# A change to a kernel

A Trainium2 kernel in raw Bass. Each change is traced through the code before it is run; then its result is given, and at the end why.

## The inputs

The reference program's inputs, by name, type and shape:

~~~text
L0_attn_a_x: float32 [8, 512, 128]
L0_attn_a_time_maa_x: float32 [128]
L0_attn_a_time_maa_w: float32 [128]
L0_attn_a_time_maa_k: float32 [128]
L0_attn_a_time_maa_v: float32 [128]
L0_attn_a_time_maa_r: float32 [128]
L0_attn_a_time_maa_g: float32 [128]
L0_attn_a_time_maa_w1: float32 [128, 160]
L0_attn_a_time_maa_w2: float32 [5, 32, 128]
L0_attn_a_time_decay: float32 [128]
L0_attn_a_time_decay_w1: float32 [128, 64]
L0_attn_a_time_decay_w2: float32 [64, 128]
L0_attn_a_time_faaaa: float32 [16, 8]
L0_attn_a_W_r: float32 [128, 128]
L0_attn_a_W_k: float32 [128, 128]
L0_attn_a_W_v: float32 [128, 128]
L0_attn_a_W_g: float32 [128, 128]
L0_attn_a_W_o: float32 [128, 128]
L0_attn_a_ln_gamma: float32 [128]
L0_attn_a_ln_beta: float32 [128]
L0_attn_b_Wq: float32 [128, 128]
L0_attn_b_Wk: float32 [128, 128]
L0_attn_b_Wv: float32 [128, 128]
L0_attn_b_Wo: float32 [128, 128]
L0_attn_b_Wqp: float32 [128, 128]
L0_attn_b_Wkp: float32 [128, 128]
L0_attn_b_lambda_raw: float32 [16]
L0_ffn_router_w: float32 [8, 128]
L0_ffn_w1: float32 [8, 256, 128]
L0_ffn_w2: float32 [8, 128, 256]
~~~

## The kernel

This version passes the check below. Parts that the changes do not touch are left out, as marked.

~~~python
from contextlib import ExitStack
import numpy as np
import concourse.bass as bass
from concourse import mybir
ALU = mybir.AluOpType
ACT = mybir.ActivationFunctionType
F32 = mybir.dt.float32
F32R = mybir.dt.float32r
BF16 = mybir.dt.bfloat16
AX_X = mybir.AxisListType.X
P = 128
NB = 8
T = 512
TC = T // P
NT = NB * TC
C = 128
H = 16
HD = C // H
NE = 8
# ... lines 20 to 28 left out
def constants():
# ... lines 30 to 32 left out
    for half in range(2):
        sel[rows, 32 * half + 16 * half + head_of_channel] = 1.0
# ... lines 35 to 78 left out
class Loaded:
# ... lines 80 to 86 left out
    def wait(self, engine):
        engine.wait_ge(self.landed, self.full)
class Rows:
    def __init__(self, nc, ctx):
        def sb(name, shape):
            return ctx.enter_context(nc.sbuf_tensor(name, shape, F32))
        self.x, self.ident = sb("x_rows", [P, NT * C]), sb("identity", [P, P])
        self.minus_half, self.codes = sb("minus_half", [P, TC]), sb("expert_codes", [P, TC * NE])
        self.loaded = ctx.enter_context(nc.semaphore("loaded"))
        self.rest_loaded = ctx.enter_context(nc.semaphore("rest_loaded"))
        self.started = ctx.enter_context(nc.semaphore("started"))
def load(nc, aps, rows, mixing, experts, attention):
    EARLY = 2 * T
    x, ident, codes, sel = rows.x, rows.ident, rows.codes, aps["selections"]
    with nc.Block() as block:
        @block.sync
        def _(sp):
            sp.dma_start(x[:, 0:EARLY], aps["x"][:, 0:EARLY]).then_inc(rows.loaded, 16)
            sp.dma_start(ident[:], aps["ident"]).then_inc(rows.loaded, 16)
# ... lines 106 to 112 left out
        def _(v):
            v.wait_ge(rows.loaded, 32)
# ... lines 115 to 118 left out
def wait_apart(engine, semaphore, value, passed):
    engine.wait_ge(semaphore, value)
    engine.sem_inc(passed, 1)
class Steps:
    def __init__(self, engine, order, call, each):
        self.engine, self.order, self.start, self.each, self.n = engine, order, call * each, each, 0
    def __call__(self, instruction):
        self.n += 1
        instruction.then_inc(self.order, 1)
        self.engine.wait_ge(self.order, self.start + self.n)
# ... lines 129 to 176 left out
def rwkv_phase(nc, x, ident, minus_half, rest_loaded, started, loads):
# ... lines 178 to 183 left out
    with ExitStack() as ctx:
        def sb(name, shape, dt=F32):
            return ctx.enter_context(nc.sbuf_tensor(f"rwkv_{name}", shape, dt))
        def ps(name, shape=(P, T), dt=F32):
            return ctx.enter_context(nc.psum_tensor(f"rwkv_{name}", list(shape), dt))
        def sem(name):
            return ctx.enter_context(nc.semaphore(f"rwkv_{name}"))
# ... lines 191 to 261 left out
        def _(pe):
# ... lines 263 to 286 left out
            def term(b, s, f, first):
# ... lines 288 to 291 left out
                rows = slice(0, 32) if f == 4 else slice(0, P)
# ... lines 293 to 311 left out
            def spread_v(b, s, n, first):
# ... lines 313 to 317 left out
                rows = slice(0, HALF) if j < 4 else slice(HALF, P)
# ... lines 319 to 321 left out
            def sum_k(b, half, first):
                pe.wait_ge(rs_ready, b * J + 4 * half + 4)
                if half == 0 and not first:
                    pe.wait_ge(y_order, (b - 1) * STEPS + SCALED)
                for q in range(4):
                    last = mm(ps_y[32 * q:32 * q + 32, :], sel[:, 32 * half:32 * half + 32],
                              rs[:, 4 * half + q, :], start=(half == 0), stop=False)
# ... lines 329 to 396 left out
        def _(act):
            fn = nc.scalar.activation
            loads.wait(act)
            def wait(semaphore, value):
                act.wait_ge(semaphore, value)
# ... lines 402 to 569 left out
                        if not first:
                            v.wait_ge(s_done, b * 4 - 3)
                        stt(ruk[:], recept[:, s, :], col[:, U:U + 1], key[:, s, :], ALU.mult,
                            ALU.mult).then_inc(ruk_ready, 1)
                    scan(b, s, n, first)
                    if not first and n < 2:
                        tail(b - 1, 1 - s, n)
                    if not last:
                        front(b + 1, 1 - s, n)
                    if not first and n >= 2:
                        tail(b - 1, 1 - s, n)
                    if n == 4 and not (late or last):
                        norm.statistics(v, b + 2, negative=True)
            norm.on_vector(v, 1, (turned, 1))
            for slot in range(J):
                front(0, 0, slot, first=True)
            v.wait_ge(rest_loaded, 32)
            chunk(0, 0, first=True)
            with v.Fori(0, NB // 2 - 2) as i:
                chunk(i * 2 + 1, 1)
                chunk(i * 2 + 2, 0)
            chunk(NB - 3, 1)
            chunk(NB - 2, 0, late=True)
            chunk(NB - 1, 1, last=True)
            for slot in range(J):
                tail(NB - 1, 1, slot)
def attention_stage(nc, x, ident, minus_half, started, loads):
    UH, FR, ROWS = H // 2, 24, 96
    PIECES, TILES = 20, 22
    SLOTS = range(PIECES)
    SCALE = HD ** -0.5
    PLACE = {0: (0, 4 * P), 1: (4 * P, 3 * P), 3: (7 * P, P), 2: (8 * P, 2 * P)}
# ... lines 602 to 608 stand in the diff
    for b in range(NB):
        order += [("M0b", b)]
        order += [("A0", b + 2)] if b + 2 < NB else []
        order += [("E1", b - 1)] if b else []
        order += [("M1a", b)]
        order += [("FT", b - 1), ("FW", b - 1)] if b else []
        order += [("M1b", b)]
        order += [("A1", b + 2)] if b + 2 < NB else []
        order += [("E0", b)]
        order += [("M0a", b + 1)] if b < LAST else []
    order += [("E1", LAST), ("FT", LAST), ("FW", LAST)]
    TURN = {use: n for n, use in enumerate(order)}
    MAXIMA = []
    for half in range(2):
        h = 4 * half
        MAXIMA += [(0, h, 4), (1, h, 2), (1, h + 2, 2)]
        MAXIMA += [(t, h + n, 1) for n in range(4) for t in (2, 3)]
    def maxima_at(k):
        return [k] if k < 8 else [8, 9] if k == 8 else [k + 1] if k < 18 else [19, 20] if k == 18 else [21]
    with ExitStack() as ctx:
        def sb(name, shape, dt=F32):
            return ctx.enter_context(nc.sbuf_tensor(f"attn_{name}", shape, dt))
        def ps(name, shape, dt=F32):
            return ctx.enter_context(nc.psum_tensor(f"attn_{name}", list(shape), dt))
        def sem(name):
            return ctx.enter_context(nc.semaphore(f"attn_{name}"))
        w, mean_head, mask_f32, col = loads.tiles
        W_Q, W_K, W_QP, W_KP, W_V, W_O = (n * P for n in range(6))
        LAMBDA, ONE, EPS, QUARTER = (slice(n, n + 1) for n in (0, 2, 3, 4))
        scratch = [nc.dram_tensor(f"attn_kept{b}", (2, 6, HD, H, T), F32, kind="Internal").ap() for b in range(NB)]
        value_kept = [nc.dram_tensor(f"attn_values{b}", (P, FULL), F32, kind="Internal").ap() for b in range(NB)]
        norm = Norm(nc, sb, sem, x, minus_half, started)
# ... lines 641 to 644 left out
        value = [sb(f"value{s}", [P, 7, T]) for s in range(2)]
        parts = [sb(f"parts{s}", [P, 6, T], F32R) for s in range(2)]
# ... lines 647 to 653 left out
        neg_max = [sb(f"neg_max{half}", [4 * TC, 2, P], F32R) for half in range(2)]
# ... lines 655 to 659 left out
        early = [flat_early[0][:, 0:FULL], flat_early[1][:, 0:FULL], flat_probs[:, 0:FULL], flat_probs[:, FULL:2 * FULL],
                 flat_ones[:, 0:FULL]]
        early = [tile.rearrange("p (n t) -> p n t", t=T) for tile in early]
        xT = [flat_probs[:, 2 * FULL + s * T:2 * FULL + (s + 1) * T] for s in range(2)]
        ps_p, ps_q = ps("ps_p", [P, 2, T]), ps("ps_q", [P, 2, T])
        ps_t, ps_v = ps("ps_t", [P, T]), ps("ps_v", [P, T])
        ps_o, ps_f = ps("ps_o", [P, T]), ps("ps_f", [P, T])
        ps_g, ps_h = [ps_p[:, 0, :], ps_p[:, 1, :], ps_t[:]], [ps_q[:, 0, :], ps_q[:, 1, :], ps_v[:]]
        prepared, zeroed, filled = sem("prepared"), sem("zeroed"), sem("filled")
        LAMBDA_READY, COLUMNS_READY, CAST = 1, 2, 3
        turned, xT_ready = sem("turned"), sem("xT_ready")
        phase_done, qk_done, v_done = sem("phase_done"), sem("qk_done"), sem("v_done")
        tanh_done, size_done, cos_done = sem("tanh_done"), sem("size_done"), sem("cos_done")
        q_copied, v_copied = sem("q_copied"), sem("v_copied")
        stored = {b: sem(f"stored{b}") for b in range(3, NB)}
        loaded = [sem(f"loaded{n}") for n in range(2)]
        def by_side(name):
            return [sem(f"{name}{s}") for s in range(2)]
        soft_step, softplus_ready, amp_step = by_side("soft_step"), by_side("softplus_ready"), by_side("amp_step")
        SIZE, EXP, LOG, SQUARE, INVERSE, SOFT_STEPS = 1, 2, 3, 4, 5, 5
        AMP_STEPS = 3
        high_ready, low_ready, kept = by_side("high_ready"), by_side("low_ready"), by_side("kept")
        stacked = [[sem(f"stacked{q}{half}") for half in range(2)] for q in range(2)]
        v_ready = sem("v_ready")
        f_done, f_free = sem("f_done"), sem("f_free")
        maxima_ready, neg_high, neg_low = sem("maxima_ready"), sem("neg_high"), sem("neg_low")
        neg_max_landed = [sem("neg_max_landed0"), sem("neg_max_landed1")]
        g_done, g_free = sem("g_done"), sem("g_free")
        h_done, exp_done = sem("h_done"), sem("exp_done")
        masked = sem("masked")
        av_done, o_ready = sem("av_done"), sem("o_ready")
        inv_ready = sem("inv_ready")
        def home(b):
            return value[b % 2] if b < 3 else early[b - 3]
        def values_of(b):
            return o_rows[:] if b == 0 else home(b)[:, 6, :]
# ... lines 696 to 702 stand in the diff
            def store(b):
# ... lines 704 to 718 stand in the diff
                sp.dma_start(stack[0][q][0:2 * FR, heads, :].bitcast(F32), queries[0:2 * FR]).then_inc(stacked[q][half], 16)
                sp.dma_start(stack[0][q][2 * FR:3 * FR, heads, :].bitcast(F32),
                             queries[0:FR]).then_inc(stacked[q][half], 16)
                sp.dma_start(stack[1][q][0:FR, heads, :].bitcast(F32), keys[0:FR]).then_inc(stacked[q][half], 16)
                sp.dma_start(stack[1][q][FR:3 * FR, heads, :].bitcast(F32), keys[0:2 * FR]).then_inc(stacked[q][half], 16)
# ... lines 724 to 730 stand in the diff
                sp.wait_ge(filled, s + 1)
# ... lines 732 to 764 stand in the diff
            def use(name, b):
                if TURN[name, b]:
                    pe.wait_ge(f_free, TURN[name, b])
            def turn(n):
                pe.wait_ge(norm.normed, n + 1)
                if n >= 1:
                    pe.wait_ge(xT_ready, n)
                for t in range(TC):
                    last = nc.tensor.transpose(ps_t[:, t * P:(t + 1) * P], norm.xn[:, t * P:(t + 1) * P], ident[:])
                last.then_inc(turned, 1)
            def phases(n):
                pe.wait_ge(xT_ready, n + 1)
                if n >= 1:
                    pe.wait_ge(tanh_done, n)
                for s, at in enumerate((W_QP, W_KP)):
                    last = mm(ps_p[:, s, :], w[:, at:at + P], xT[n % 2], start=True, stop=True)
                last.then_inc(phase_done, 1)
            def queries_and_keys(n):
                if n >= 1:
                    pe.wait_ge(q_copied, n)
                for s, at in enumerate((W_Q, W_K)):
                    last = mm(ps_q[:, s, :], w[:, at:at + P], xT[n % 2], start=True, stop=True)
                last.then_inc(qk_done, 1)
            def values(n):
                if n >= 1:
                    pe.wait_ge(v_copied, n)
                for t in range(TC):
                    last = mm(ps_v[:, t * P:(t + 1) * P], xT[n % 2][:, t * P:(t + 1) * P], w[:, W_V:W_V + P],
                              start=True, stop=True)
                last.then_inc(v_done, 1)
            def mean(name, b):
# ... lines 796 to 799 left out
            def scores_for_maximum(u, m):
                b, q = u // 2, u % 2
                part = m % 11
                if part == 0:
                    pe.wait_ge(stacked[q][m // 11], (b + 1) * STACK)
# ... lines 805 to 817 left out
                if part == 0:
# ... lines 819 to 823 left out
                elif part <= 2:
                    i = part - 1
# ... lines 826 to 833 left out
                else:
                    free(m)
                    score(m, 0, start=True, stop=False)
                    if part % 2 == 0:
                        close(m - 1, 0).then_inc(g_done, 1)
                        close(m, 0).then_inc(g_done, 1)
            def turn_maxima(name, b, u):
                half = int(name.endswith("b"))
                pe.wait_ge(g_free, u * TILES + 11 * half + 11)
                use(name, b)
                nc.tensor.transpose(ps_f[0:4 * TC, 0:P],
                                    maxima[:, u % 2, 4 * half:4 * half + 4, :].rearrange("p h t -> p (h t)"),
                                    ident[:]).then_inc(f_done, 1)
            def scores(b, q, k):
                u = b * 2 + q
                n = u * PIECES + k
                if k % 10 == 0:
                    pe.wait_ge(neg_max_landed[k // 10], (u + 1) * 32)
# ... lines 852 to 867 left out
            def weigh_values(b, g, j):
                if j == 0 and g % 2 == 0:
                    pe.wait_ge(v_ready, b + 1)
# ... lines 871 to 895 left out
                              start=True, stop=True)
                last.then_inc(f_done, 1)
            def between(b, q, k):
                g, at = 2 * q + k // 10, k % 10
                if at in (3, 5) and (b or g):
                    for j in ((0, 1) if at == 3 else (2, 3)):
                        weigh_values(b - (g == 0), (g - 1) % 4, j)
                if at == 2:
                    if g == 0:
                        turn_maxima("M0b", b, 2 * b)
                    elif g == 1:
                        turn_maxima("M1a", b, 2 * b + 1)
                    elif g == 2:
                        turn_maxima("M1b", b, 2 * b + 1)
                    elif b < LAST:
                        turn_maxima("M0a", b + 1, 2 * b + 2)
                if g == 1 and at == 5 and b:
                    turn_normalised(b - 1)
                if g == 1 and at == 8 and b:
                    project(b - 1)
                if g == 0 and at == 5 and b + 2 < NB:
                    mean("A0", b + 2)
                if g == 2 and at == 5 and b + 2 < NB:
                    mean("A1", b + 2)
                if at == 8 and g == 0 and b:
                    turn_output("E1", b - 1)
                if at == 9 and g == 2:
                    turn_output("E0", b)
            loads.wait(pe)
            pe.wait_ge(prepared, COLUMNS_READY)
            turn(0)
            for n in range(NB):
# ... lines 928 to 934 stand in the diff
                values(n)
                if n + 2 < NB:
                    turn(n + 2)
            pe.wait_ge(prepared, CAST)
            pe.wait_ge(tanh_done, NB)
            for m in range(TILES):
                scores_for_maximum(0, m)
                if m == 14:
                    turn_maxima("M0a", 0, 0)
                if m == 18:
                    mean("A0", 1)
                if m == 20:
                    mean("A1", 1)
            pe.wait_ge(q_copied, NB)
            pe.wait_ge(v_copied, NB)
            for b in range(NB):
                for q in range(2):
                    for k in SLOTS:
                        scores(b, q, k)
                        if b * 2 + q + 1 < 2 * NB:
                            for m in maxima_at(k):
                                scores_for_maximum(b * 2 + q + 1, m)
                        between(b, q, k)
            for j in range(TC):
                weigh_values(LAST, 3, j)
            turn_output("E1", LAST)
            turn_normalised(LAST)
            project(LAST)
        @block.scalar
        def _(act):
            fn = nc.scalar.activation
            def turned_copy(n):
# ... lines 967 to 970 left out
            def phase(n):
                act.wait_ge(phase_done, n + 1)
                if FIRST[n] == 2:
                    for s in range(2):
                        act.wait_ge(low_ready[s], 3)
# ... lines 976 to 982 left out
                sine, cosine = (sides(home(FIRST[n]))[:, :, x, :] for x in (2, 1))
                fn(sine, sine, ACT.Sin, scale=PI)
                fn(cosine, cosine, ACT.Sin, scale=-PI, bias=col[:, QUARTER]).then_inc(cos_done, 1)
            def size(b, s):
                if b < 3:
                    act.wait_ge(q_copied, TURN_OF[b] + 1)
                else:
                    wait_loaded(act, b)
                if b >= 1:
                    act.wait_ge(amp_step[s], b * AMP_STEPS - 2)
                fn(soft[:, s, :], value[b % 2][:, 3 * s, :], ACT.Abs).then_inc(soft_step[s], 1)
            def exponential_of_size(b, s):
                act.wait_ge(soft_step[s], b * SOFT_STEPS + SIZE)
                fn(soft[:, s, :], soft[:, s, :], ACT.Exp, scale=-1.0).then_inc(soft_step[s], 1)
            def log_of_sum(b, s):
                act.wait_ge(soft_step[s], b * SOFT_STEPS + EXP)
                fn(soft[:, s, :], soft[:, s, :], ACT.Ln, bias=col[:, ONE]).then_inc(soft_step[s], 1)
            def squares(b, s):
                act.wait_ge(softplus_ready[s], b + 1)
                fn(soft[:, s, :], amp[:, s, :], ACT.Square).then_inc(soft_step[s], 1)
            def log_of_mean(b, s):
                act.wait_ge(f_done, TURN[f"A{s}", b] + 1)
                fn(soft[:, s, :], ps_f[:], ACT.Ln, bias=col[:, EPS]).then_inc(f_free, 1)
            def inverse(b, s):
                act.wait_ge(f_free, TURN[f"A{s}", b] + 1)
                fn(soft[:, s, :], soft[:, s, :], ACT.Exp, scale=-0.5).then_inc(soft_step[s], 1)
            def high(b, s, part):
                if part:
                    act.wait_ge(amp_step[s], b * AMP_STEPS + 1 + part)
                elif b < 3:
                    act.wait_ge(q_copied, TURN_OF[b] + 1)
# ... lines 1014 to 1020 stand in the diff
                g = 2 * q + k // 10
                if k % 10 == 0 and b * 4 + g >= 2:
                    act.wait_ge(av_done, b * 4 + g - 1)
                act.wait_ge(h_done, n + 1)
                out, h = probs[:, g % 2], (k // 5 * 2 + k % 5 // 2) % 4
                if k % 5 in (0, 2):
                    fn(out[:, h, 0:4 * P], ps_h[n % 3], ACT.Exp, scale=SCALE).then_inc(exp_done, 1)
                elif k % 5 in (1, 3):
                    fn(out[:, h, 4 * P:8 * P], ps_h[n % 3], ACT.Exp, scale=SCALE).then_inc(exp_done, 1)
                else:
                    h = k // 5 * 2 % 4
                    fn(out[:, h:h + 2, 8 * P:10 * P], ps_h[n % 3].rearrange("p (h n) -> p h n", h=2),
                       ACT.Exp, scale=SCALE).then_inc(exp_done, 1)
            def take_output(b, q):
                act.wait_ge(av_done, b * 4 + 2 * q + 2)
                if b or q:
                    act.wait_ge(f_done, TURN["E0", b] + 1 if q else TURN["E1", b - 1] + 1)
                fn(o_rows[:], ps_o[:], ACT.Copy).then_inc(o_ready, 1)
            def take_maxima(name, b, u):
                half = int(name.endswith("b"))
                act.wait_ge(f_done, TURN[name, b] + 1)
                if u:
                    act.wait_ge(neg_max_landed[half], u * 32)
                fn(neg_max[half][:, 0, :], ps_f[0:4 * TC, 0:P], ACT.Copy, scale=-1.0).then_inc(neg_high, 1)
            def send_maxima(u, half):
                act.wait_ge(neg_low, 2 * u + half + 1)
                for part in range(2):
                    act.dma_start(stack[0][u % 2][ROWS + part:ROWS + part + 1, 4 * half:4 * half + 4, :].bitcast(F32),
                                  neg_max[half][:, part, :].bitcast(F32)).then_inc(neg_max_landed[half], 16)
            def turned_output(b):
                act.wait_ge(f_done, TURN["FT", b] + 1)
                fn(oT, ps_f[:], ACT.Copy).then_inc(f_free, 1)
            def features(b, k):
# ... lines 1054 to 1067 left out
                if k == 9:
                    high(b, 0, 0)
# ... lines 1070 to 1073 left out
                if k == 14:
                    high(b, 0, 1)
                if k == 16:
                    high(b, 0, 2)
                if k == 18:
                    squares(b, 1)
                if k == 20:
                    high(b, 1, 0)
# ... lines 1082 to 1085 left out
                if k == 34:
                    high(b, 1, 1)
                if k == 36:
                    high(b, 1, 2)
            def between(b, q, k):
                g, at = 2 * q + k // 10, k % 10
                if at == 3:
# ... lines 1093 to 1097 left out
                        take_maxima("M1b", b, 2 * b + 1)
                    elif b < LAST:
                        take_maxima("M0a", b + 1, 2 * b + 2)
                if at == 5:
                    if g == 0:
                        send_maxima(2 * b, 1)
                    elif g < 3:
                        send_maxima(2 * b + 1, g - 1)
                    elif b < LAST:
                        send_maxima(2 * b + 2, 0)
                if g == 1 and at == 6 and b:
                    turned_output(b - 1)
                if at == 6 and g == 0 and b:
                    take_output(b - 1, 1)
                if at == 6 and g == 2:
                    take_output(b, 0)
                if b + 2 < NB:
                    features(b + 2, 20 * q + k)
                if b + 3 < NB:
                    features(b + 3, 20 * q + k - 40)
                if b == 0 and q == 0 and k in (0, 1):
                    for part in range(3):
                        high(1, k, part)
            loads.wait(act)
            nc.scalar.preload_act_table_set("silu_and_others")
            fn(col[:, 1:2], col[:, 0:1], ACT.Tanh).then_inc(prepared, 1)
            act.wait_ge(prepared, COLUMNS_READY)
            turned_copy(0)
            for n in range(NB):
                if 1 < n + 1 < NB:
                    turned_copy(n + 1)
                phase(n)
# ... lines 1130 to 1142 stand in the diff
                        exponential_of_size(0, s)
                        log_of_sum(0, s)
                    for s in range(2):
                        squares(0, s)
                    for s in range(2):
                        log_of_mean(0, s)
                        inverse(0, s)
                    nc.scalar.preload_act_table_set("silu_and_others")
            nc.scalar.preload_act_table_set("natural_log_exp_and_others")
            for s in range(2):
                size(1, s)
                exponential_of_size(1, s)
                log_of_sum(1, s)
            for s in range(2):
                squares(1, s)
            take_maxima("M0a", 0, 0)
            send_maxima(0, 0)
            for s in range(2):
                log_of_mean(1, s)
                inverse(1, s)
            for k in range(-8, 0):
                features(2, k)
            for b in (5, 6):
                act.wait_ge(stored[b], 16)
            for b in range(NB):
                for q in range(2):
                    for k in SLOTS:
                        exponentials(b, q, k)
                        between(b, q, k)
            take_output(LAST, 1)
            turned_output(LAST)
        @block.gpsimd
        def _(pool):
            def place_values(b):
                if b >= 2:
                    pool.wait_ge(av_done, 4 * (b - 1))
                if b >= 3:
                    wait_loaded(pool, b)
                else:
                    pool.wait_ge(v_copied, TURN_OF[b] + 1)
                to = v_ones[:, b % 2].rearrange("p t (q h) c -> p (t q) h c", q=2)
                source = (values_of(0) if b == 0 else value[b % 2][:, 6, :]).rearrange("p (n h d) -> p n h d", h=UH, d=HD)
                nc.gpsimd.tensor_copy(to[:, :, 0:4, 0:HD], source[:, :, 0:4, :])
                nc.gpsimd.tensor_copy(to[:, :, 4:8, 16:16 + HD], source[:, :, 4:8, :]).then_inc(v_ready, 1)
            def zero_above(b, g):
                pool.wait_ge(exp_done, (b * 4 + g + 1) * 10)
                for j in range(TC):
                    at = PLACE[j][0]
                    tile = probs[:, g % 2, :, at:at + P]
                    nc.gpsimd.affine_select(out=tile, in_=tile, compare_op=ALU.is_ge, fill=0.0, base=0,
                                            pattern=[[0, 4], [1, P]], channel_multiplier=-1).then_inc(masked, 1)
            for s in range(2):
                nc.gpsimd.memset(parts[s][:, 0, :].bitcast(F32), float(s)).then_inc(filled, 1)
            norm.on_pool(pool, 0)
            norm.on_pool(pool, 1)
            def fill(s):
                pool.wait_ge(stored[3 + s], 16)
                nc.gpsimd.memset(late[s][64:P].bitcast(F32), float(s)).then_inc(filled, 1)
# ... lines 1201 to 1210 stand in the diff
                pool.wait_ge(filled, 4 + 2 * s + 1)
                each = v_ones[:, s].rearrange("p t (q h) c -> p (t q) h c", q=2)
                nc.gpsimd.memset(each[:, :, 0:4, HD:HD + 1], 1.0)
                nc.gpsimd.memset(each[:, :, 4:8, 16 + HD:16 + HD + 1], 1.0).then_inc(filled, 1)
                pool.wait_ge(filled, 4 + 2 * s + 2)
                place_values(s)
            for b in range(NB):
                for g in range(4):
                    zero_above(b, g)
                    if g == 0 and 1 <= b < LAST:
                        place_values(b + 1)
        @block.vector
        def _(v):
            tt, ts, stt = nc.vector.tensor_tensor, nc.vector.tensor_scalar, nc.vector.scalar_tensor_tensor
            def take_queries(n):
                v.wait_ge(qk_done, n + 1)
                nc.vector.tensor_copy(sides(home(FIRST[n]))[:, :, 0, :], ps_q[:]).then_inc(q_copied, 1)
            def take_values(n):
                v.wait_ge(v_done, n + 1)
                nc.vector.tensor_copy(values_of(FIRST[n]), ps_v[:]).then_inc(v_copied, 1)
            def softplus(b, s):
                v.wait_ge(soft_step[s], b * SOFT_STEPS + LOG)
                if b >= 1:
                    v.wait_ge(amp_step[s], b * AMP_STEPS)
                stt(amp[:, s, :], value[b % 2][:, 3 * s, :], 0.0, soft[:, s, :], ALU.max,
                    ALU.add).then_inc(softplus_ready[s], 1)
            def amplitude(b, s):
                v.wait_ge(soft_step[s], b * SOFT_STEPS + INVERSE)
                if s == 0:
                    last = stt(amp[:, 0, :], amp[:, 0, :], col[:, LAMBDA], soft[:, 0, :], ALU.mult, ALU.mult)
                else:
                    last = tt(amp[:, 1, :], amp[:, 1, :], soft[:, 1, :], ALU.mult)
                last.then_inc(amp_step[s], 1)
            def scale_circle(b, s, part):
# ... lines 1245 to 1247 left out
                one = value[b % 2][:, 3 * s + part, :]
                tt(one, one, amp[:, s, :], ALU.mult).then_inc(amp_step[s], 1)
            def low(b, s, part):
                v.wait_ge(high_ready[s], 3 * b + part + 1)
                tt(parts[s][:, 3 + part, :], value[b % 2][:, 3 * s + part, :], parts[s][:, part, :].bitcast(F32),
                   ALU.subtract).then_inc(low_ready[s], 1)
# ... lines 1254 to 1262 left out
            def split_maxima(name, b, u):
                half = int(name.endswith("b"))
                v.wait_ge(neg_high, 2 * u + half + 1)
                stt(neg_max[half][:, 1, :], ps_f[0:4 * TC, 0:P], -1.0, neg_max[half][:, 0, :].bitcast(F32), ALU.mult,
                    ALU.subtract).then_inc(neg_low, 1)
                v.wait_ge(neg_low, 2 * u + half + 1)
# ... lines 1269 to 1286 left out
            def features(b, k):
# ... lines 1288 to 1295 left out
                if k == 13:
                    low(b, 0, 0)
                if k == 15:
                    softplus(b, 1)
                if k == 16:
                    low(b, 0, 1)
                if k == 18:
                    low(b, 0, 2)
                if k == 22:
                    low(b, 1, 0)
# ... lines 1306 to 1311 left out
                if k == 36:
                    low(b, 1, 1)
                if k == 38:
                    low(b, 1, 2)
            def between(b, q, k):
                g, at = 2 * q + k // 10, k % 10
                if at == 3:
# ... lines 1319 to 1324 left out
                    elif b < LAST:
                        split_maxima("M0a", b + 1, 2 * b + 2)
                if g == 1 and at == 9 and b:
                    add_output(b - 1)
                if at == 9 and g == 0 and b:
                    normalise("E1", b - 1)
                if at == 0 and g == 3:
                    normalise("E0", b)
                if b + 2 < NB:
                    features(b + 2, 20 * q + k)
                if b + 3 < NB:
                    features(b + 3, 20 * q + k - 40)
                if b == 0 and q == 0 and k in (2, 3):
                    for part in range(3):
                        low(1, k - 2, part)
            norm.statistics(v, 0)
            loads.wait(v)
            v.wait_ge(prepared, LAMBDA_READY)
            nc.vector.memset(col[:, ONE], 1.0)
            nc.vector.memset(col[:, EPS], AMP_EPS)
            nc.vector.memset(col[:, QUARTER], PI / 2)
            ts(col[:, LAMBDA], col[:, 1:2], LAMBDA_MAX, None, ALU.mult).then_inc(prepared, 1)
            norm.scale(v, 0, None, FIRST[0])
            norm.statistics(v, 1, FIRST[1])
            norm.scale(v, 1, (turned, 1), FIRST[1])
            norm.statistics(v, 2, FIRST[2])
            nc.vector.tensor_copy(mask[:], mask_f32[:])
            nc.vector.tensor_copy(ident_b[:], ident[:]).then_inc(prepared, 1)
            for n in range(NB):
                if n + 2 < NB:
                    norm.scale(v, n + 2, (turned, n + 2), FIRST[n + 2])
                if n + 3 < NB:
# ... lines 1357 to 1363 stand in the diff
                    for s in range(2):
# ... lines 1365 to 1373 stand in the diff
            take(0, range(11, 15))
            split_maxima("M0a", 0, 0)
            take(0, range(15, TILES))
            for s in range(2):
                amplitude(1, s)
                scale_circle(1, s, 1)
                scale_circle(1, s, 2)
            for k in range(-8, 0):
                features(2, k)
            for b in range(NB):
                for q in range(2):
                    for k in SLOTS:
                        u = b * 2 + q + 1
                        if u < 2 * NB:
                            take(u, maxima_at(k))
                        between(b, q, k)
            normalise("E1", LAST)
            add_output(LAST)
def moe_phase(nc, phase, rows, loads, sources=None):
    x, ident, minus_half, codes, started = rows.x, rows.ident, rows.minus_half, rows.codes, rows.started
    HT = HC * T
    GATE_STEPS = 16
    EARLY = 4
    PIECES = 4
    PIECE = NE * HC * P // PIECES
    WEIGHED_AT = {3: [0], 4: [1, 2], 5: [3, 4]}
    WHEN = {
        1: dict(stats=(0, 0), scale=(0, 0), turn=(0, 1), copies=(0, 1), route=(0, 2), gates=[(0, 2 + n) for n in range(5)],
                fold=(0, 7)),
        2: dict(stats=(0, 1), scale=(0, 2), turn=(0, 3), copies=(0, 4), route=(1, 0), gates=[(1, n) for n in range(5)],
                fold=(1, 5)),
        3: dict(stats=(1, 0), scale=(1, 1), turn=(1, 2), copies=(1, 3), route=(1, 6),
# ... lines 1406 to 1418 left out
    with ExitStack() as ctx:
        def sb(name, shape, dt=F32):
            return ctx.enter_context(nc.sbuf_tensor(f"{phase}_{name}", shape, dt))
        def ps(name, shape=(P, 512), dt=F32):
            return ctx.enter_context(nc.psum_tensor(f"{phase}_{name}", list(shape), dt))
        def sem(name):
            return ctx.enter_context(nc.semaphore(f"{phase}_{name}"))
        scratch = [nc.dram_tensor(f"{phase}_gates{s}", (NE * TC, P), F32, kind="Internal").ap() for s in range(2)]
# ... lines 1427 to 1459 left out
        low_ready, y_kept = sem("low_ready"), sem("y_kept")
# ... lines 1461 to 1468 left out
        gate_landed = [[sem(f"gate_landed{s}{half}") for half in range(2)] for s in range(2)]
# ... lines 1470 to 1476 left out
        def w1_piece(n):
            return slice(n * PIECE, (n + 1) * PIECE)
        def w2_first_halves(n):
            half = slice(n * NE // 2, (n + 1) * NE // 2)
            return (w2_cols[:].rearrange("p (e k c) -> p e k c", e=NE, k=HC)[:, half, 0, :],
                    w2_high[:].rearrange("p (e c) -> p e c", e=NE)[:, half, :],
                    w2_low[:].rearrange("p (e c) -> p e c", e=NE)[:, half, :])
        block = ctx.enter_context(nc.Block())
        @block.sync
        def _(sp):
            if sources is not None:
                loads.load(sp, *sources)
            for c in range(NB):
                sp.wait_ge(gate_rows_ready, c + 1)
                sp.dma_start(scratch[c % 2], gate_rows[:]).then_inc(gate_kept, 16)
# ... lines 1492 to 1494 left out
                for e in range(NE):
                    row = scratch[c % 2][e * TC:(e + 1) * TC, :].rearrange("t p -> (t p)")
                    sp.dma_start(gate_all[:, c % 2, e, :], row.partition_broadcast(P)).then_inc(gate_landed[c % 2][e // 4], 16)
        @block.tensor
        def _(pe):
# ... lines 1500 to 1520 left out
            def up(g):
# ... lines 1522 to 1526 left out
                for k in range(HC):
                    if g >= 2:
                        pe.wait_ge(gelu_done, (g - 2) * HC + k + 1)
                    cols = slice((e * HC + k) * P, (e * HC + k + 1) * P)
# ... lines 1531 to 1534 left out
            def down(g):
# ... lines 1536 to 1540 left out
                first, second = slice(e * C, (e + 1) * C), slice((e * HC + 1) * C, (e * HC + 2) * C)
                pe.wait_ge(gelu_done, g * HC + 2)
                mm(ps_y[s][:], w2_cols[:, second], hidden[:, s, T:], start=True, stop=False)
                pe.wait_ge(low_ready, g + 1)
# ... lines 1545 to 1580 left out
        def _(act):
# ... lines 1582 to 1609 left out
            def round_w2(n):
                source, high, _ = w2_first_halves(n)
                nc.scalar.copy(high, source).then_inc(rounded, 1)
# ... lines 1613 to 1648 left out
        def _(v):
# ... lines 1650 to 1660 left out
            def gates(c, part):
                at = c * GATE_STEPS
                if part == 0:
# ... lines 1664 to 1669 left out
                if part == 1:
# ... lines 1671 to 1676 left out
                if part == 2:
# ... lines 1678 to 1684 left out
                if part == 3:
# ... lines 1686 to 1692 left out
                if part == 4:
# ... lines 1694 to 1732 left out
            def split_w2(n):
                v.wait_ge(rounded, W2_STEP[n])
                source, high, low = w2_first_halves(n)
                tt(low, source, high.bitcast(F32), ALU.subtract).then_inc(split, 1)
            def low_hidden(g):
# ... lines 1738 to 1741 left out
                tt(hidden_low[:, s, :], hidden[:, s, 0:T], hidden_high[:, s, :].bitcast(F32),
                   ALU.subtract).then_inc(low_ready, 1)
# ... lines 1744 to 1748 left out
            for part in range(3):
                gates(0, part)
            split_w1(1)
            for part in (3, 4):
                gates(0, part)
# ... lines 1754 to 1780 left out
def program(nc, aps, out):
    with ExitStack() as ctx:
# ... lines 1783 to 1795 left out
        stored = ctx.enter_context(nc.semaphore("stored"))
        with nc.Block() as block:
            @block.sync
            def _(sp):
                sp.dma_start(out, rows.x[:]).then_inc(stored, 16)
                sp.wait_ge(stored, 16)
# ... lines 1802 to 1812 left out
~~~

## The check

Each version is built for the chip and then run in the instruction-level simulator with its race detector on. The run must end, and the outputs must be finite and agree with the reference within bounds. A version can fail by a data race, a semaphore race, a deadlock, NaN or inf, wrong values, a read of memory that it has not written, or a refusal by the build. The simulator fills memory that was never written with NaN and refuses most reads of bytes that still belong to an earlier tile. The race detector takes semaphore waits and drains, with what follows from them, as order. Queue order serves between TensorE's matmuls and transposes, except in the row-tile case below; on another engine it does not order a compute instruction's write after an earlier compute instruction's read, whatever the distance. It also counts as data races, when nothing orders them, two engines on one PSUM bank and 32-partition quadrant, reads included; two matmuls from different row tiles of one tiling mode into one bank and quadrant; and two Pool instructions in which different Q7 cores both read or both write the same 16 partitions, the cores being counted from each operand's start partition. A wait on an engine's compute instruction covers its earlier compute instructions. Most reads of SBUF or PSUM bytes last written under another tensor's name are refused, padding included.

## Change 1, to the kernel above

~~~diff
--- before.py
+++ after.py
@@ -602,7 +602,7 @@
     PT = 10 * P
     LAST = NB - 1
     FULL = 7 * T
-    STACK = 4 * 16
+    STACK, KEPT = 4 * 16, 2 * 16
     FIRST = [0, 3, 4, 1, 5, 6, 7, 2]
     TURN_OF = {b: n for n, b in enumerate(FIRST)}
     order = [("A0", 0), ("A1", 0), ("M0a", 0), ("A0", 1), ("A1", 1)]
@@ -696,7 +696,7 @@
         def sides(tile):
             return tile[:, 0:6, :].rearrange("p (s n) t -> p s n t", s=2)
         def wait_loaded(engine, b):
-            engine.wait_ge(loaded[b % 2], (b - 1) // 2 * 16)
+            engine.wait_ge(loaded[b % 2], (b - 1) // 2 * 32)
         block = ctx.enter_context(nc.Block())
         @block.sync
         def _(sp):
@@ -704,15 +704,25 @@
                 sp.wait_ge(cos_done, TURN_OF[b] + 1)
                 sp.wait_ge(v_copied, TURN_OF[b] + 1)
                 sp.dma_start(value_kept[b], home(b).rearrange("p n t -> p (n t)")).then_inc(stored[b], 16)
-            def fetch(b):
-                sp.wait_ge(stored[b], 16)
-                for s in range(2):
-                    sp.wait_ge(low_ready[s], 3 * (b - 1))
-                sp.wait_ge(v_ready, b - 1)
-                sp.dma_start(value[b % 2][:].rearrange("p n t -> p (n t)"), value_kept[b]).then_inc(loaded[b % 2], 16)
-            def keep(b, s):
-                sp.wait_ge(low_ready[s], 3 * b + 3)
-                sp.dma_start(scratch[b][s].rearrange("n d h t -> (d h) n t"), parts[s][:].bitcast(F32)).then_inc(kept[s], 16)
+            def fetch(b, part):
+                if part == 0:
+                    sp.wait_ge(stored[b], 16)
+                    for s in range(2):
+                        sp.wait_ge(low_ready[s], 3 * (b - 1))
+                    sp.wait_ge(v_ready, b - 1)
+                at = slice(0, 3 * T) if part == 0 else slice(3 * T, FULL)
+                sp.dma_start(value[b % 2][:].rearrange("p n t -> p (n t)")[:, at],
+                             value_kept[b][:, at]).then_inc(loaded[b % 2], 16)
+            def keep(b, s, part):
+                if part == 0:
+                    sp.wait_ge(high_ready[s], 3 * b + 3)
+                else:
+                    sp.wait_ge(low_ready[s], 3 * b + 3)
+                at = slice(3 * part, 3 * part + 3)
+                sp.dma_start(scratch[b][s].rearrange("n d h t -> (d h) n t")[:, at, :],
+                             parts[s][:, at, :].bitcast(F32)).then_inc(kept[s], 16)
+            def sent(u, half):
+                sp.wait_ge(neg_max_landed[half], (u + 1) * 32)
             def stack_heads(b, q, half):
                 at, heads = q * UH + 4 * half, slice(4 * half, 4 * half + 4)
                 queries, keys = (scratch[b][s].rearrange("n d h t -> (n d) h t")[:, at:at + 4, :] for s in range(2))
@@ -724,7 +734,7 @@
             def refill(b, q, half):
                 if (q, half) == (0, 0):
                     for s in range(2):
-                        sp.wait_ge(kept[s], 16 * (b + 2))
+                        sp.wait_ge(kept[s], KEPT * (b + 2))
                 sp.wait_ge(h_done, (b * 2 + q) * PIECES + 10 * half + 10)
                 stack_heads(b + 1, q, half)
             for s in range(2):
@@ -732,33 +742,44 @@
                 sp.dma_start(stack[s][0][64:P].bitcast(F32),
                              parts[s][64:P, 0:1, :].broadcast_to([P - 64, UH, T]).bitcast(F32)).then_inc(zeroed, 16)
             store(3)
-            store(4)
-            keep(0, 0)
-            keep(0, 1)
+            for s in range(2):
+                for part in range(2):
+                    keep(0, s, part)
             sp.wait_ge(zeroed, 32)
             for s in range(2):
-                sp.wait_ge(kept[s], 16)
+                sp.wait_ge(kept[s], KEPT)
             stack_heads(0, 0, 0)
             stack_heads(0, 0, 1)
+            store(4)
             store(5)
             sp.wait_ge(filled, 4)
             stack_heads(0, 1, 0)
             store(6)
             stack_heads(0, 1, 1)
             store(7)
-            keep(1, 0)
-            for b in range(NB):
-                if b < LAST:
-                    keep(b + 1, 1)
-                    refill(b, 0, 0)
+            keep(1, 0, 0)
+            keep(1, 0, 1)
+            keep(1, 1, 0)
+            for b in range(LAST):
+                keep(b + 1, 1, 1)
+                sent(2 * b, 1)
+                refill(b, 0, 0)
                 if b + 3 < NB:
-                    fetch(b + 3)
+                    fetch(b + 3, 0)
+                sent(2 * b + 1, 0)
+                if b + 3 < NB:
+                    fetch(b + 3, 1)
+                refill(b, 0, 1)
                 if b + 2 < NB:
-                    keep(b + 2, 0)
-                if b < LAST:
-                    refill(b, 0, 1)
-                    refill(b, 1, 0)
-                    refill(b, 1, 1)
+                    keep(b + 2, 0, 0)
+                sent(2 * b + 1, 1)
+                if b + 2 < NB:
+                    keep(b + 2, 0, 1)
+                refill(b, 1, 0)
+                sent(2 * b + 2, 0)
+                if b + 2 < NB:
+                    keep(b + 2, 1, 0)
+                refill(b, 1, 1)
         @block.tensor
         def _(pe):
             mm = nc.tensor.matmul
@@ -928,7 +949,7 @@
                 phases(n)
                 if n == 0:
                     turn(1)
-                if n == 4:
+                if n == 2:
                     mean("A0", 0)
                     mean("A1", 0)
                 queries_and_keys(n)
@@ -1014,7 +1035,7 @@
                 else:
                     wait_loaded(act, b)
                 if b >= 1:
-                    act.wait_ge(kept[s], 16 * b)
+                    act.wait_ge(kept[s], KEPT * b)
                 fn(parts[s][:, part, :], value[b % 2][:, 3 * s + part, :], ACT.Copy).then_inc(high_ready[s], 1)
             def exponentials(b, q, k):
                 n = (b * 2 + q) * PIECES + k
@@ -1130,13 +1151,13 @@
                 if n == 0:
                     turned_copy(1)
                 phase_size(n)
-                if n == 4:
+                if n == 2:
                     act.wait_ge(zeroed, 32)
-                if n in (4, 5):
+                if n in (2, 3):
                     for part in range(3):
-                        high(0, n - 4, part)
+                        high(0, n - 2, part)
                 circle(n)
-                if n == 3:
+                if n == 1:
                     nc.scalar.preload_act_table_set("natural_log_exp_and_others")
                     for s in range(2):
                         size(0, s)
@@ -1201,10 +1222,10 @@
                 pool.wait_ge(filled, 2 + s + 1)
             for n in range(2, NB):
                 pool.wait_ge(norm.rstd_ready, n)
-                if n in (6, 7):
-                    fill(n - 6)
                 norm.on_pool(pool, n)
             pool.wait_ge(norm.rstd_ready, NB)
+            for s in range(2):
+                fill(s)
             pool.wait_ge(stored[7], 16)
             for s in range(2):
                 nc.gpsimd.memset(v_ones[:, s], 0.0).then_inc(filled, 1)
@@ -1357,7 +1378,7 @@
                     norm.statistics(v, n + 3, FIRST[n + 3])
                 take_queries(n)
                 take_values(n)
-                if n == 3:
+                if n == 1:
                     v.wait_ge(prepared, COLUMNS_READY)
                     for s in range(2):
                         softplus(0, s)
@@ -1365,9 +1386,9 @@
                         amplitude(0, s)
                         scale_circle(0, s, 1)
                         scale_circle(0, s, 2)
-                if n in (4, 5):
+                if n in (2, 3):
                     for part in range(3):
-                        low(0, n - 4, part)
+                        low(0, n - 2, part)
             take(0, range(11))
             for s in range(2):
                 softplus(1, s)
~~~

### Trace

1. The hunks, in order.
- `KEPT = 2 * 16`: a new constant.
- `wait_loaded`: threshold `(b - 1) // 2 * 32` on `loaded[b % 2]`.
- `fetch(b, part)`, `keep(b, s, part)`: each DMA is cut in two; `keep` part 0 waits `high_ready`. New `sent(u, half)` waits `neg_max_landed[half]`.
- `refill`: `kept` threshold `KEPT * (b + 2)`.
- SP body: `store(4)` moves behind `stack_heads(0, 0, 1)`; the main loop is reordered and runs `range(LAST)`.
- PE: `mean("A0", 0)` and `mean("A1", 0)` move from n = 4 to n = 2.
- ACT: `kept` threshold in `high`; block 0's softplus work moves to n = 1, its `high` to n = 2, 3.
- Pool: both `fill` calls move behind the norm loop.
- Vector: block 0's softplus and amplitude move to n = 1, `low` to n = 2, 3.

2. `loaded` counts. Each block now adds 16 + 16. For b = 3 and 4 the wait is 32, for 5 and 6 it is 64, for 7 it is 96: one, two and three full fetches on that parity. The DMA page of the Trainium skill warns that two DMAs sharing a semaphore can fill an intermediate count early. Can fetch(5) add to `loaded[1]` while somebody still waits for 32? Its part 0 waits `low_ready[s]` >= 12 and `v_ready` >= 4, which puts it behind block 3's `low` calls (behind its `high` calls) and `place_values(3)`. Part 1 follows on the same queue. Only the full total is waited for, so both column ranges, 0:3T and 3T:7T, have landed. Closed.

3. `kept` counts. `keep(b, s, 0)` reads `parts[s][:, 0:3]` after `high_ready[s]` >= 3b + 3; part 1 reads `3:6` after `low_ready[s]` >= 3b + 3. Who overwrites them? `high(b + 1, s, ...)` waits `kept[s]` >= 32(b + 1), which needs both parts of every block through b. `low(b + 1)` waits `high_ready` and so inherits that. Can `keep(b)` raise `kept` before ACT's waits in `high(b)` pass? It follows all three of them through `high_ready`. The scratch slices partition the six planes, and `refill(b, 0, 0)` waits 32(b + 2) on both sides: 64 at b = 0, 96 at b = 1, 256 at b = 6. Every plane is in DRAM before it is read.

4. Is each `keep` issued exactly once, early enough? Before the loop: blocks 0 (all four) and 1 except (1, 1, 1). Trip b issues (b + 1, 1, 1), then (b + 2, 0, 0), (b + 2, 0, 1), (b + 2, 1, 0). Trip 6 issues (7, 1, 1) and stops. Complete. At trip b, `high(b + 2, 0, 0)` runs at slot (b, 0, 9) and needs `keep(b + 1, 0, 1)` from trip b - 1; `high(b + 2, 1, 0)` at (b, 1, 0) needs `keep(b + 1, 1, 1)`, first in trip b. Closed.

5. Deadlock through the new `sent` waits. ACT sends (2b, 1) at (b, 0, 5), (2b + 1, 0) at (b, 0, 15), (2b + 1, 1) at (b, 1, 5), (2b + 2, 0) at (b, 1, 15).
- `sent(2b, 1)` precedes `refill(b, 0, 0)`, which already waits `h_done` 40b + 10, slot (b, 0, 9). PE first needs that refill at (b, 1, 0).
- `sent(2b + 1, 0)` precedes `refill(b, 0, 1)`, whose `h_done` is 40b + 20; PE needs it at m = 11, slot (b, 1, 10).
- `sent(2b + 1, 1)` precedes `refill(b, 1, 0)`, needed at (b + 1, 0, 0).
- `sent(2b + 2, 0)` and `keep(b + 2, 1, 0)` precede `refill(b, 1, 1)`, needed at (b + 1, 0, 10). The last `high` of that side is at `features` 36, slot (b, 1, 16).
The producing slot lies before the consuming slot each time. `fetch(b + 3, 1)` behind slot (b, 0, 15) is first wanted by `features(b + 3, -8)` or later, from (b, 1, 12). The last trip, b = 6, waits for u = 14 at most, which M0a of block 7 supplies. No cycle.

6. Semaphore race on `neg_max_landed`. SP is a new waiter beside PE and ACT: can the next send raise the count before SP's wait passes? After `sent(2b, 1)`, the next increment on half 1 is `send_maxima(2b + 1, 1)` at (b, 1, 5). It needs PE's M1b transpose at (b, 1, 2), behind PE's wait on `stacked[0][0]` at (b, 1, 0), which SP feeds after `sent`. Similarly, (2b + 2, 0) needs M0a at (b, 1, 12), behind `stacked[0][1]` at (b, 1, 10); (2b + 2, 1) needs M0b at (b + 1, 0, 2), behind `stacked[1][0]` at (b + 1, 0, 0); (2b + 3, 0) needs M1a at (b + 1, 0, 12), behind `stacked[1][1]` at (b + 1, 0, 10). All four are ordered by semaphores.

7. Block 0's earlier schedule. ACT at n = 1, after `circle(1)`, runs `size(0, s)`: `q_copied` >= 1. Vector reaches `softplus(0, s)` after `take_values(1)`, which needs PE `values(1)`. Then `log_of_mean` waits PE's mean, behind `phases(2)`: it needs `xT_ready` 3 (`turned_copy(2)`, top of ACT's n = 1) and `tanh_done` 2. The line incrementing `tanh_done` is left out; `phase(1)` or the `phase_size(1)`/`circle(1)` calls precede the moved block. PE's `turn(3)` wants `normed` 4, and Vector's `norm.scale(v, 3, ...)` precedes its softplus. No cycle. `A0` and `A1` remain the first two users of `ps_f`, as `order` says.

8. Data of that move. `scale_circle(0, ...)` changes `value[0]` planes that `circle(0)` wrote; its first lines are left out. Vector's wait for `INVERSE` covers ACT's earlier `circle(0)`. `high(0, 0, ...)` at n = 2 waits `zeroed` 32 before writing the `parts` rows that the zeroing DMAs read. `low(0, s, ...)` at n = 2, 3 matches `high` at 2, 3. Block 2 reuses `value[0]` at turn 7 behind `low_ready[s]` >= 3, still earlier. Closed.

9. SP start and Pool. `store(3)` needs turn 1, then the four keeps need turns 2 and 3, then `store(4)` needs turn 2. Pool's `fill(0)` waits `stored[3]`, `fill(1)` waits `stored[4]`; SP issues both before its wait for `filled` 4. Does Pool wait on SP while SP waits on Pool? `stored[7]` is asked for only after both fills have raised `filled` to 4, and SP needs no later count. ACT's waits for `stored[5]` and `stored[6]` come after the turns loop. `late` is defined in left-out lines; its waits for the same two stores remain. The fills leave the norm loop with nothing in that loop depending on them.

10. Weighing. The riskiest additions are SP's `sent` waits, exposed both to a cycle and to an unordered later increment; `refill` following each one, with PE's `stacked` wait before the next maxima transpose, closes both. The split DMA counts agree at all printed waiters. The residual doubt lies in left-out lines. The forecast is that the version passes.

Verdict before the run: it passes the check (chance of passing: 86 in 100).

### Result

The version passed the check. It also gave the right result on a Trainium2 chip.

## Why change 1 passed

A near version failed with a data race:

~~~text
RaceCondition: Serialization hazard (Pool instruction with Q7 core 4 writing SBUF partitions 64-79 then Pool instruction with Q7 core 0 writing SBUF partitions 64-79): the earlier instruction is Pool instruction #141 and engine Pool is only synchronized with Pool instructions through #140 when the current instruction issues; two Q7 cores both reading, or both writing, the same 16 SBUF partitions at the same time can corrupt data and hang the Pool engine (seen on trn2 hardware). Make the Pool engine wait for the earlier instruction's completion before it issues the current one.
Earlier instruction:
[cut]
~~~

From that version to this one (the hunks that bear on the fault; 7 others are left out):

~~~diff
--- before.py
+++ after.py
@@ -1203,7 +1224,7 @@
                 pool.wait_ge(norm.rstd_ready, n)
                 norm.on_pool(pool, n)
+            pool.wait_ge(norm.rstd_ready, NB)
             for s in range(2):
                 fill(s)
-            pool.wait_ge(norm.rstd_ready, NB)
             pool.wait_ge(stored[7], 16)
             for s in range(2):
~~~

The riskiest place is Pool, where `fill(s)` now follows the last `norm.on_pool(pool, n)`. Its memset targets `late[s][64:P]`; the operand starts at partition 64, so Q7 core 0 writes 64-79. The message's earlier instruction writes those partitions with core 4, which fits an operand starting at partition 0, likely the last `on_pool`, whose body is left out. The rule, from the message, is that Pool must wait for the earlier instruction's completion before a different core writes the same 16 partitions; the GPSIMD page agrees that consecutive Pool instructions are no barrier between cores.

`pool.wait_ge(norm.rstd_ready, NB)` stands before both fills and supplies that completion. The near version had this wait after them, so `fill(0)` followed the last `on_pool` call with only `stored[3]` awaited between them, and the message shows Pool synchronized through #140, not #141. In the kernel before the change, each fill stood behind `pool.wait_ge(norm.rstd_ready, n)` in the loop, before that trip's `on_pool`. After a fill, `pool.wait_ge(filled, 2 + s + 1)` orders what follows.

The split DMAs hold by their doubled totals: 32 per `kept` block and per `loaded` block. The new `sent` waits precede the refills that PE needs before the next maxima transpose.

The trace in hindsight. The forecast was right. Steps 2 to 6 close the DMA counts, the cycle and the `neg_max_landed` order, and their thresholds recount. Step 9 studied the moved fills only for deadlock and stored counts; it never asked which Q7 cores write partitions 64-79, nor named the `rstd_ready` wait that decides the near version.

Step 4 is false at the first trip: "needs `keep(b + 1, 0, 1)` from trip b - 1"; for b = 0, `keep(1, 0, 1)` is issued before the loop.

Step 7 rested on the left-out `tanh_done` increment, step 8 on the left-out opening of `scale_circle`, and step 9 on the left-out definition of `late`. The pass settles these doubts for the check.

To carry over. When a Pool instruction on a partition sub-range moves next to full-partition Pool work, work out each one's Q7 cores from its operand's start partition and find the completion wait between them.
